# # Reworked start-up schedule of the ViT tower kernel: row 1's scaling split across engines, PE warm-up products, and reordered early convolution, table and load work

A Trainium2 kernel in raw Bass, reviewed for correctness before it was run.

## The reference

~~~python
import numpy as np
import jax
import jax.numpy as jnp
def _softmax(x, axis=-1):
    return jax.nn.softmax(x, axis=axis)
def _gelu(x):
    return jax.nn.gelu(x, approximate=True)
def _silu(x):
    return jax.nn.silu(x)
def _sigmoid(x):
    return jax.nn.sigmoid(x)
def _layernorm(x, axis=-1, eps=1e-05):
    m = jnp.mean(x, axis=axis, keepdims=True)
    v = jnp.var(x, axis=axis, keepdims=True)
    return (x - m) / jnp.sqrt(v + eps)
def _scatter_add(tgt, idx, src, axis=0):
    return tgt.at[idx].add(src)
def _segment_sum(src, seg, n):
    return jax.ops.segment_sum(src, seg, n)
kernel_name = 'mk_vit_tower_cls_d1_tok_img512_r4_086c2f'
def setup_inputs(seed: int=0):
    np.random.seed(seed)
    _w = jnp.asarray
    def _rec_inputs():
        import jax
        import jax.numpy as jnp
        _rk = jax.random.key(seed)
        x = -0.000190493 + 0.999948 * jax.random.normal(jax.random.fold_in(_rk, 1), (64, 2, 104, 104), jnp.float32)
        cls_tok = 0.02 * jax.random.normal(jax.random.fold_in(_rk, 5), (1, 1, 128), jnp.float32)
        return (x, cls_tok)
    x, cls_tok = _rec_inputs()
    def _L0_tok_setup():
        import jax, jax.numpy as jnp
        import numpy as np
        HP = 4
        PATCH = 8
        EPS = 1e-07
        def _shifts(x):
            h, w = (x.shape[2], x.shape[3])
            pad2 = ((0, 0), (0, 0))
            left_up = jnp.pad(x[:, :, HP:, :w - HP], pad2 + ((0, HP), (HP, 0)))
            right_up = jnp.pad(x[:, :, HP:, HP:], pad2 + ((0, HP), (0, HP)))
            left_down = jnp.pad(x[:, :, :h - HP, :w - HP], pad2 + ((HP, 0), (HP, 0)))
            right_down = jnp.pad(x[:, :, :h - HP, HP:], pad2 + ((HP, 0), (0, HP)))
            return (left_up, right_up, left_down, right_down)
        key = jax.random.key(seed)
        k1, k2, k3, k4 = jax.random.split(key, 4)
        B, C, S = (128, 2, 104)
        embed_dim = 128
        x = jax.random.normal(k1, (B, C, S, S), dtype=jnp.float32)
        gamma = 1.0 + 0.05 * jax.random.normal(k2, (10, S, S), dtype=jnp.float32)
        beta = 0.05 * jax.random.normal(k3, (10, S, S), dtype=jnp.float32)
        W = 0.02 * jax.random.normal(k4, (embed_dim, 10, PATCH, PATCH), dtype=jnp.float32)
        b = jnp.zeros((embed_dim,), dtype=jnp.float32)
        return {'x': x, 'gamma': gamma, 'beta': beta, 'W': W, 'b': b}
    _L0_tok_all = _L0_tok_setup()
    _L0_tok_in = {k: v for k, v in _L0_tok_all.items() if k in ('gamma', 'beta', 'W', 'b')}
    del _L0_tok_all
    def _L0_attn_setup():
        import jax, jax.numpy as jnp
        import numpy as np
        from jax import lax
        B, T, D = (16, 1024, 128)
        LR = 0.01
        key = jax.random.key(seed)
        k1, k2, k3, k4 = jax.random.split(key, 4)
        scale = 1.0 / jnp.sqrt(jnp.float32(D))
        return {'x': jax.random.normal(k1, (B, T, D), dtype=jnp.float32), 'Wq': jax.random.normal(k2, (D, D), dtype=jnp.float32) * scale, 'Wk': jax.random.normal(k3, (D, D), dtype=jnp.float32) * scale, 'Wv': jax.random.normal(k4, (D, D), dtype=jnp.float32) * scale, 'memory0': jnp.zeros((D, D), dtype=jnp.float32)}
    _L0_attn_all = _L0_attn_setup()
    _L0_attn_in = {k: v for k, v in _L0_attn_all.items() if k in ('Wq', 'Wk', 'Wv', 'memory0')}
    del _L0_attn_all
    def _L0_ffn_setup():
        import jax, jax.numpy as jnp
        import numpy as np
        MARK_AX = 0
        OP_MUL = 1
        OPCODE_BASE = 2
        ALU_LO, ALU_HI = (64, 80)
        AX_CARRY_LO, AX_CARRY_HI = (96, 112)
        OUTPUT_LO, OUTPUT_HI = (128, 144)
        NIB_A, NIB_B, RESULT, OP_START = (0, 1, 2, 3)
        GE_DIM = 160
        N_POS = 8
        N_LAYERS = 7
        OPCODE = 27
        def _decode_nibble(x16):
            return jnp.argmax(x16 > 0.5, axis=-1).astype(x16.dtype)
        key = jax.random.key(seed)
        k1, k2, k3 = jax.random.split(key, 3)
        x_bd = jax.random.uniform(k1, (4, 2048, 128), dtype=jnp.float32)
        W = jax.random.normal(k2, (N_LAYERS, GE_DIM, GE_DIM), dtype=jnp.float32) * 0.05
        b = jax.random.normal(k3, (N_LAYERS, GE_DIM), dtype=jnp.float32) * 0.01
        return {'x_bd': x_bd, 'W': W, 'b': b}
    _L0_ffn_all = _L0_ffn_setup()
    _L0_ffn_in = {k: v for k, v in _L0_ffn_all.items() if k in ('W', 'b')}
    del _L0_ffn_all
    return {'x': x, 'cls_tok': cls_tok, 'L0_tok_gamma': _L0_tok_in['gamma'], 'L0_tok_beta': _L0_tok_in['beta'], 'L0_tok_W': _L0_tok_in['W'], 'L0_tok_b': _L0_tok_in['b'], 'L0_attn_Wq': _L0_attn_in['Wq'], 'L0_attn_Wk': _L0_attn_in['Wk'], 'L0_attn_Wv': _L0_attn_in['Wv'], 'L0_attn_memory0': _L0_attn_in['memory0'], 'L0_ffn_W': _L0_ffn_in['W'], 'L0_ffn_b': _L0_ffn_in['b']}
def reference(x, cls_tok, L0_tok_gamma, L0_tok_beta, L0_tok_W, L0_tok_b, L0_attn_Wq, L0_attn_Wk, L0_attn_Wv, L0_attn_memory0, L0_ffn_W, L0_ffn_b):
    import jax
    import jax.numpy as jnp
    def _L0_tok_ref(x, gamma, beta, W, b):
        import jax, jax.numpy as jnp
        import numpy as np
        HP = 4
        PATCH = 8
        EPS = 1e-07
        def _shifts(x):
            h, w = (x.shape[2], x.shape[3])
            pad2 = ((0, 0), (0, 0))
            left_up = jnp.pad(x[:, :, HP:, :w - HP], pad2 + ((0, HP), (HP, 0)))
            right_up = jnp.pad(x[:, :, HP:, HP:], pad2 + ((0, HP), (0, HP)))
            left_down = jnp.pad(x[:, :, :h - HP, :w - HP], pad2 + ((HP, 0), (HP, 0)))
            right_down = jnp.pad(x[:, :, :h - HP, HP:], pad2 + ((HP, 0), (0, HP)))
            return (left_up, right_up, left_down, right_down)
        lu, ru, ld, rd = _shifts(x)
        concat = jnp.concatenate((x, lu, ru, ld, rd), axis=1)
        mean = jnp.mean(concat, axis=(1, 2, 3), keepdims=True)
        var = jnp.var(concat, axis=(1, 2, 3), keepdims=True)
        normed = (concat - mean) * jax.lax.rsqrt(var + EPS)
        normed = normed * gamma[None] + beta[None]
        y = jax.lax.conv_general_dilated(normed, W, window_strides=(PATCH, PATCH), padding='VALID', dimension_numbers=('NCHW', 'OIHW', 'NCHW'))
        y = y + b[None, :, None, None]
        B, E = (y.shape[0], y.shape[1])
        y = y.reshape(B, E, -1).transpose(0, 2, 1)
        return y
    def _L0_attn_ref(x, Wq, Wk, Wv, memory0):
        import jax, jax.numpy as jnp
        import numpy as np
        from jax import lax
        B, T, D = (16, 1024, 128)
        LR = 0.01
        q = jnp.einsum('btd,ed->bte', x, Wq)
        k = jnp.einsum('btd,ed->bte', x, Wk)
        v = jnp.einsum('btd,ed->bte', x, Wv)
        qT = jnp.swapaxes(q, 0, 1)
        kT = jnp.swapaxes(k, 0, 1)
        vT = jnp.swapaxes(v, 0, 1)
        def step(S, qkv):
            qt, kt, vt = qkv
            S = S + LR * jnp.einsum('bd,be->de', vt, kt)
            out = jnp.einsum('de,be->bd', S, qt)
            return (S, out)
        _, outs = lax.scan(step, memory0, (qT, kT, vT))
        return jnp.swapaxes(outs, 0, 1)
    def _L0_ffn_ref(x_bd, W, b):
        import jax, jax.numpy as jnp
        import numpy as np
        MARK_AX = 0
        OP_MUL = 1
        OPCODE_BASE = 2
        ALU_LO, ALU_HI = (64, 80)
        AX_CARRY_LO, AX_CARRY_HI = (96, 112)
        OUTPUT_LO, OUTPUT_HI = (128, 144)
        NIB_A, NIB_B, RESULT, OP_START = (0, 1, 2, 3)
        GE_DIM = 160
        N_POS = 8
        N_LAYERS = 7
        OPCODE = 27
        def _decode_nibble(x16):
            return jnp.argmax(x16 > 0.5, axis=-1).astype(x16.dtype)
        B, S, D = x_bd.shape
        mask = (x_bd[..., MARK_AX] >= 0.5) & (x_bd[..., OP_MUL] >= 0.5)
        a_lo = _decode_nibble(x_bd[..., ALU_LO:ALU_LO + 16])
        a_hi = _decode_nibble(x_bd[..., ALU_HI:ALU_HI + 16])
        b_lo = _decode_nibble(x_bd[..., AX_CARRY_LO:AX_CARRY_LO + 16])
        b_hi = _decode_nibble(x_bd[..., AX_CARRY_HI:AX_CARRY_HI + 16])
        op_val = x_bd[..., OPCODE_BASE + OPCODE]
        x_ge = jnp.zeros((B, S, N_POS, GE_DIM), dtype=x_bd.dtype)
        x_ge = x_ge.at[..., 0, NIB_A].set(a_lo)
        x_ge = x_ge.at[..., 1, NIB_A].set(a_hi)
        x_ge = x_ge.at[..., 0, NIB_B].set(b_lo)
        x_ge = x_ge.at[..., 1, NIB_B].set(b_hi)
        x_ge = x_ge.at[..., :, OP_START + OPCODE].set(op_val[..., None])
        h = x_ge
        for i in range(N_LAYERS):
            h = jnp.einsum('bspd,ed->bspe', h, W[i]) + b[i]
            if i < N_LAYERS - 1:
                h = jax.nn.relu(h)
        res_lo = jnp.clip(jnp.round(h[..., 0, RESULT]), 0, 15).astype(jnp.int32)
        res_hi = jnp.clip(jnp.round(h[..., 1, RESULT]), 0, 15).astype(jnp.int32)
        m = mask[..., None].astype(x_bd.dtype)
        add_lo = 2.0 * jax.nn.one_hot(res_lo, 16, dtype=x_bd.dtype) * m
        add_hi = 2.0 * jax.nn.one_hot(res_hi, 16, dtype=x_bd.dtype) * m
        out = x_bd.at[..., OUTPUT_LO:OUTPUT_LO + 16].add(add_lo)
        out = out.at[..., OUTPUT_HI:OUTPUT_HI + 16].add(add_hi)
        return out
    h = _L0_tok_ref(x, L0_tok_gamma, L0_tok_beta, L0_tok_W, L0_tok_b)
    h = jnp.concatenate([jnp.broadcast_to(cls_tok, (h.shape[0], 1, h.shape[2])), h], axis=1)
    h = h + _L0_attn_ref(_layernorm(h, axis=-1), L0_attn_Wq, L0_attn_Wk, L0_attn_Wv, L0_attn_memory0)
    h = h + _L0_ffn_ref(_layernorm(h, axis=-1), L0_ffn_W, L0_ffn_b)
    return h
_drawn_inputs = setup_inputs
def setup_inputs(seed=0):
    import zlib
    import numpy as np
    out = dict(_drawn_inputs(seed))
    spreads = {'L0_tok_b': (0.0, 0.1), 'L0_attn_memory0': (0.0, 0.527)}
    factors = {}
    for name, (base, spread) in spreads.items():
        noise = np.random.default_rng([zlib.crc32(name.encode()), seed]).standard_normal(out[name].shape)
        drawn = base * np.exp(spread * noise) if base else spread * noise
        out[name] = jnp.asarray(drawn.astype(out[name].dtype))
    for name, factor in factors.items():
        out[name] = (out[name] * factor).astype(out[name].dtype)
    return out
~~~

## The kernel before

This version passed the check below.

Parts that the change does not touch are left out, as marked.

~~~python
from contextlib import ExitStack
import concourse.bass as bass
from concourse import mybir
F32 = mybir.dt.float32
F32R = mybir.dt.float32r
ALU = mybir.AluOpType
ACT = mybir.ActivationFunctionType
AX = mybir.AxisListType
P = 128
B = 64
E = 128
S = 104
HALF = 4
N = S // (2 * HALF)
PATCHES = N * N
SHIFTS = 5
LR = 0.01
LN_EPS = 1e-5
TOK_EPS = 1e-7
PIXELS = 2 * SHIFTS * S * S
TILES = (PATCHES + 1) // 2
PER_GROUP = 4
GROUPS = (TILES + PER_GROUP - 1) // PER_GROUP
TOKENS = 2 * PER_GROUP
COLS = TOKENS * B
EARLY = 5
LEAD = 2
START = -LEAD * PER_GROUP
CONV_END = 71
ROW_SLOTS = 4
ROW = (N + N + 1) * B
RING = 2 * N
G_SLOTS = 10
VALUE_SLOTS = 8
STATE_SLOTS = 8
H_SLOTS = 5
H2_SLOTS = 6
OUT_SLOTS = 6
PRODUCTS = 3
TERM_ROWS = PRODUCTS * TOKENS * 2
STAT_CHUNKS = [(0, 16), (16, 16), (32, 20), (52, 16), (68, 16), (84, 12), (96, 8)]
STATS = [(0, 4, "mid", 3), (100, 4, "mid", 3), (0, 4, "edge", 2), (100, 4, "edge", 2),
         (4, 48, "edge", 3), (52, 44, "edge", 3), (96, 4, "edge", 3)] + [(4 * q, 4, "mid", 5) for q in range(1, 25) if q not in (21, 22, 23)]
SCALAR_PART, SCALAR_ROWS = 5, (84, 12)
WQ, WK, WV, MEM, IDENT, SAME = range(6)
# ... lines 46 to 49 left out
TOP, BOTTOM = 3, 1
LAST_ROW = N * (N - 1)
def pieces(g, s):
    a, z = tokens_of(g)[0], tokens_of(g)[-1] + 1
    if s == TOP + 1:
        a = max(a, N)
    if s == BOTTOM + 1:
        z = min(z, LAST_ROW)
    if a >= z:
        return []
    cuts, out = [a, z], []
    cuts[1:1] = [t for t in range(a + 1, z) if t % RING == 0 or (s == TOP and t == N)]
    for a, z in zip(cuts, cuts[1:]):
        mid = a + (z - a + 1) // 2 if z - a > 4 else z
        out += [(a, mid - a)] + ([(mid, z - mid)] if mid < z else [])
    return out
def conv_items(g):
    return [(g, s, a, n) for s in range(SHIFTS) for a, n in pieces(g, s)]
LATE_ITEMS = [item for g in range(EARLY, GROUPS) for item in conv_items(g)]
LATE_COST = [n for _, _, _, n in LATE_ITEMS]
FIRST = (2, 2, 1, 1, 1, 1, 1, 1)
def late_item_step(i):
    if i < sum(FIRST):
        return START + next(k for k in range(len(FIRST)) if i < sum(FIRST[:k + 1]))
    return int(sum(LATE_COST[sum(FIRST):i]) / sum(LATE_COST[sum(FIRST):]) * CONV_END)
ITEM_STEPS = [late_item_step(i) for i in range(len(LATE_ITEMS))]
GROUP_STEP = {g: max(st for (gi, _, _, _), st in zip(LATE_ITEMS, ITEM_STEPS) if gi == g) for g in range(EARLY, GROUPS)}
def last_group_of_row(r):
    return (N * r + N - 1) // TOKENS
TAIL = PER_GROUP * (GROUPS - 4)
BACK = 4
# ... lines 81 to 87 left out
    return affine_step(t // PER_GROUP) + 1 + t % PER_GROUP
LAST = GROUPS - 2
LAST_TILES = range(PER_GROUP * LAST, TILES)
EARLY_ROWS = 4
BY_SCALAR = ((2, 4), (3, 4), (4, 3))
BY_VECTOR = ((4, 4),)
ROW_4_TOKENS = {-7: (0, 5), -6: (5, 4), -4: (9, 4)}
EARLY_TOKENS = TOKENS * EARLY
CORNER = 3 * N
def pool_scales(r, s):
    return SHIFTS * (r - 1) + s + 1 - len([at for at in BY_SCALAR + BY_VECTOR if at <= (r, s)])
FIRST_SCALES = (-7, -5, -4, -3, -2)
def scale_step(r, s):
    if r == EARLY_ROWS:
        return FIRST_SCALES[s]
    g = last_group_of_row(r - 2)
    steps = [st for (gi, si, _, _), st in zip(LATE_ITEMS, ITEM_STEPS) if gi == g and si == s]
    return 1 + max(steps)
LATE_SCALES = [(r, s, scale_step(r, s)) for r in range(EARLY_ROWS, N) for s in range(SHIFTS)
               if (r, s) not in BY_SCALAR + BY_VECTOR + ((N - 1, BOTTOM + 1),)]
def tower(nc, x_rows, x_windows, first_offsets, first_gamma, gamma, beta, weight, top_weight, last_row, smalls, bias, owners, cls_tok,
          out, parked):
    with ExitStack() as ctx:
        def sb(name, shape, dtype=F32):
            return ctx.enter_context(nc.sbuf_tensor(name, shape, dtype))
        def pb(name):
            return ctx.enter_context(nc.psum_tensor(name, [P, 512], F32))
        def sem(name):
            return ctx.enter_context(nc.semaphore(name))
# ... lines 117 to 218 left out
        cls_t_ready = sem("cls_t_ready")
        columns_done = sem("columns_done")
        columns_ready = sem("columns_ready")
        tables_done = sem("tables_done")
        table_high_ready = sem("table_high_ready")
        table_low_ready = sem("table_low_ready")
        terms_zero = sem("terms_zero")
        stats_step = sem("stats_step")
        sums_ready = sem("sums_ready")
        scalar_sums_ready = sem("scalar_sums_ready")
        image_sums_done = sem("image_sums_done")
        image_var_ready = sem("image_var_ready")
        image_power_ready = sem("image_power_ready")
        scale_parts_step = sem("scale_parts_step")
        scale_cols_zero = sem("scale_cols_zero")
        scale_cols_ready = sem("scale_cols_ready")
        scale_rows_done = sem("scale_rows_done")
        own_scales_ready = sem("own_scales_ready")
        scaled_first = sem("scaled_first")
        scaled_rows = sem("scaled_rows")
        scaled_by_scalar = sem("scaled_by_scalar")
        scaled_by_vector = sem("scaled_by_vector")
        corner_scaled = sem("corner_scaled")
        owners_in = sem("owners_in")
        owners_zero = sem("owners_zero")
        picks_ready = sem("picks_ready")
        picked = sem("picked")
        early_rows_ready = sem("early_rows_ready")
        conv_step = sem("conv_step")
# ... lines 248 to 309 left out
        def banks_of(t):
            g = t // PER_GROUP
            if g == LAST - 1:
                return turn_ps, conv_ps[0]
            if g == LAST:
                return conv_ps[1], vr_ps
            return (second_ps, None) if g > LAST else (first_ps, second_ps)
        def ln2_col(t):
            return t if t < PER_GROUP else t + 1
        def ln2_cols(g):
            return ln2_col(ln2_tiles(g)[0]), ln2_col(ln2_tiles(g)[-1]) + (2 if g == 0 else 1)
        def last_cols(part):
            return (ln2_col(LAST_TILES[0]), ln2_col(LAST_TILES[3])) if part == 0 else (ln2_col(LAST_TILES[3]), ln2_col(TILES - 1) + 1)
        def last_part(buf, part):
            at = PER_GROUP + 3 * part
            return buf[:, LAST + BACK, at:at + 3 - part]
        def wait_scaled(eng, s, a, n):
            last = (a + n - 1) // N
            if a // N == 0:
                eng.wait_ge(scaled_first, s + 1)
            if a + n - 1 == CORNER:
                eng.wait_ge(corner_scaled, s + 1)
                last -= 1
            if (last, s) in BY_SCALAR:
                eng.wait_ge(scaled_by_scalar, BY_SCALAR.index((last, s)) + 1)
            elif (last, s) in BY_VECTOR:
                eng.wait_ge(scaled_by_vector, 1)
            elif last > 0:
                eng.wait_ge(scaled_rows, pool_scales(last, s))
        def wait_group(eng, g):
            if g < EARLY:
                eng.wait_ge(g_whole, g + 1)
            else:
                eng.wait_ge(g_ready, g + 1)
        def tile_of(buf, slots, t):
            at = (t % PER_GROUP) * E
            return buf[t // PER_GROUP % slots][:, at:at + E]
        def scale_shift(eng, r, s):
            offsets = (r if s < 3 else r - 1) % ROW_SLOTS
            right = N + (s - 1) % 2
            window = rows[:, r % ROW_SLOTS, 0:N] if s == 0 else rows[:, offsets, right:right + N]
            skip = 1 if r * N == CORNER else 0
            gains = gam_first[:, s] if r == 0 else gam[:, s, r * N + skip:r * N + N]
            if (r, s) == (N - 1, BOTTOM):
                gains = bottom[:, E:E + N]
            at = r % 2 * N
            return eng.tensor_tensor(scaled[:, s, at + skip:at + N], window[:, skip:N],
                                     gains.unsqueeze(2).to_broadcast([P, N - skip, B]), ALU.mult)
        block = ctx.enter_context(nc.Block())
        @block.sync
        def _(sp):
            def load_row(r):
                if r >= ROW_SLOTS:
                    sp.wait_ge(scaled_rows, pool_scales(r - 3, SHIFTS - 1))
                    sp.wait_ge(scaled_by_scalar, len([at for at in BY_SCALAR if at[0] <= r - 3]))
                    if r - 3 >= EARLY_ROWS:
                        sp.wait_ge(scaled_by_vector, 1)
                    if r - 3 >= CORNER // N:
                        sp.wait_ge(corner_scaled, SHIFTS)
                sp.dma_start(rows[:, r % ROW_SLOTS], x_windows[:, r]).then_inc(row_in[r % ROW_SLOTS], 16)
            def load_images(i):
                row, count = STAT_CHUNKS[i]
                sp.dma_start(images[:, row:row + count], x_rows[:, row:row + count]).then_inc(images_in[i], 16)
            def store(g):
                sp.wait_ge(result_ready, g + 1)
                if g in (LAST - 2, LAST - 1):
                    sp.wait_ge(pool_finished, g - LAST + 3)
                count = len(tiles_of(g))
                block_of = result[g % OUT_SLOTS].rearrange("p (k e) -> p k e", e=E)
                for half in range(2):
                    sp.dma_start(out[:, bass.ds(1 + TOKENS * g + half, count, 2)],
                                 block_of[half * B:half * B + B, 0:count]).then_inc(stored[g % OUT_SLOTS], 16)
            sp.dma_start(gam_first[:], first_gamma).then_inc(first_gamma_in, 16)
            sp.dma_start(rows[:, 0, 0:N], x_windows[:, 0, 0:N]).then_inc(row_in[0], 16)
            sp.dma_start(wt[:], weight).then_inc(weight_in, 16)
            sp.dma_start(rows[:, 0, N:2 * N + 1], x_windows[:, 0, N:2 * N + 1]).then_inc(first_right_in, 16)
            sp.dma_start(rows[:, ROW_SLOTS - 1, N:2 * N], first_offsets).then_inc(first_offsets_in, 16)
            sp.dma_start(top_wt[:], top_weight).then_inc(top_in, 16)
            sp.dma_start(gam[:], gamma).then_inc(gamma_in, 16)
            load_row(1)
            sp.dma_start(bet[:], beta).then_inc(beta_in, 16)
            sp.dma_start(small[:], smalls).then_inc(small_in, 16)
            load_images(0)
            load_images(1)
            load_row(2)
            load_images(2)
            load_images(3)
            load_images(4)
            load_images(5)
            load_images(6)
            sp.wait_ge(scaled_first, TOP + 1)
            load_row(3)
            load_row(4)
            for blk in range(2):
                count = P if blk == 0 else PATCHES - P
                sp.wait_ge(table_low_ready, blk + 1)
                sp.dma_start(parked[blk * P:blk * P + count], term_parts[0:count, blk].bitcast(F32)).then_inc(terms_parked, 16)
            sp.wait_ge(terms_zero, 1)
            sp.wait_ge(terms_parked, 32)
            full = PATCHES // TOKENS
            for prod, part in enumerate((0, 1, 0)):
                at, src = prod * 2 * TOKENS, parked[EARLY_TOKENS:full * TOKENS, :, part].rearrange("(g j) k e -> (j k) g e", j=TOKENS)
                sp.dma_start(terms[at:at + 2 * TOKENS, EARLY:full].bitcast(F32), src).then_inc(terms_in, 16)
                sp.dma_start(terms[at:at + 2, full].bitcast(F32), parked[full * TOKENS, :, part]).then_inc(terms_in, 16)
            next_row = 5
            for t in range(START, TAIL):
                if t == 0:
                    sp.dma_start(bottom[:], last_row).then_inc(bottom_in, 16)
                while next_row < N and (next_row - 3 < EARLY_ROWS or scale_step(next_row - 3, SHIFTS - 1) < t):
                    load_row(next_row)
                    next_row += 1
                for g in range(GROUPS):
# ... lines 422 to 439 left out
        def _(pe):
            def conv(item):
                g, s, a, n = item
                if s == 0 and a == tokens_of(g)[0] and g >= 2:
# ... lines 444 to 446 left out
                held = wt[:, s]
                if s == TOP and a < N:
                    pe.wait_ge(top_in, 16)
                    held = top_wt[:]
                if s == BOTTOM and a >= LAST_ROW:
                    pe.wait_ge(bottom_in, 16)
                    held = bottom[:, 0:E]
                last = pe.matmul(conv_ps[g % 2][:, at:at + n * B], held, scaled[:, s, a % RING:a % RING + n],
                                 start=first, stop=(g < EARLY and s >= TOP and (s == SHIFTS - 1 or a < N)), skip_group_check=True)
                if a + n == tokens_of(g)[-1] + 1:
                    last.then_inc(conv_step, 2 if (g, s) == (0, TOP) else 1)
                    if s == SHIFTS - 1 and g >= EARLY:
                        pe.wait_ge(terms_in, 16 * 2 * PRODUCTS)
                        cols = len(tokens_of(g)) * B
                        pe.matmul(conv_ps[g % 2][:, 0:cols], terms[:, g], own_scales[:, 0:cols], start=False, stop=True,
                                  skip_group_check=True).then_inc(group_done, 1)
            def conv_shifts(g, a, z):
                for item in conv_items(g):
                    if a <= item[1] < z:
                        conv(item)
            def late_conv(t, half):
                share = [i for i, st in enumerate(ITEM_STEPS) if st == t]
                mid = (len(share) + 1) // 2
                for i in share[:mid] if half == 0 else share[mid:]:
                    conv(LATE_ITEMS[i])
            def early(g):
                if g > 2:
                    pe.wait_ge(g_whole, g - 1)
                pe.matmul(early_bank(g)[:, 0:COLS], terms[:, g], own_scales[:], start=True, stop=True).then_inc(early_terms, 1)
            def turn(g):
                wait_group(pe, g)
# ... lines 478 to 483 left out
            def vr(t):
                g, at = t // PER_GROUP, (t % PER_GROUP) * E
                pe.wait_ge(low_ready, g + 1)
                if t == 1:
                    pe.wait_ge(g_whole, EARLY)
                if t in LAST_TILES[2:4]:
                    pe.wait_ge(state_ready, states_to(TAIL + 3))
# ... lines 491 to 495 left out
            def products(g):
                tiles = tiles_of(g)
                pe.wait_ge(vr_ready, tile_no(tiles[-1]))
                for t in tiles:
# ... lines 500 to 503 left out
                    if t < TILES - 1:
                        second = pe.matmul(second_bank[:, at:at + E], values[B:P, slot, 0], values[B:P, slot, 1], start=True,
                                           stop=True, skip_group_check=True)
                first.then_inc(first_done, len(tiles))
                if tiles[-1] < TILES - 1:
                    second.then_inc(second_done, len(tiles))
# ... lines 510 to 559 left out
                pe.wait_ge(h2_ready, tile_no(TAIL - 1))
                reads(g)
                products(LAST)
                pe.wait_ge(state_ready, states_to(TAIL + 7))
                reads(g + 1)
                vr(TAIL + 12)
                products(LAST + 1)
                reads(LAST)
                reads(LAST + 1)
            pe.wait_ge(weight_in, 16)
            conv_shifts(0, 0, SHIFTS)
            pe.wait_ge(gamma_in, 16)
            pe.wait_ge(beta_in, 16)
            for kind, table in enumerate((bet, gam)):
                for i in range(SHIFTS):
                    last = pe.matmul(turn_ps[:, kind * PATCHES:kind * PATCHES + PATCHES], wt[:, i], table[:, i], start=(i == 0),
                                     stop=(i == SHIFTS - 1), skip_group_check=True)
            last.then_inc(columns_done, 1)
            pe.wait_ge(small_in, 16)
            pe.wait_ge(centered, 3)
            pe.matmul(out_ps[:, 0:E], wk_c[:], wq_c[:], start=True, stop=True, skip_group_check=True)
            pe.matmul(out_ps[:, E:2 * E], center[:], small[:, WV], start=True, stop=True,
                      skip_group_check=True).then_inc(products_done, 1)
            pe.matmul(first_ps[:, 0:E], wq_c[:], small[:, MEM], start=True, stop=False, skip_group_check=True)
            pe.wait_ge(columns_ready, 2)
            for blk, ps in enumerate((turn_ps, second_ps)):
                count = P if blk == 0 else PATCHES - P
                for kind in range(2):
                    last = pe.transpose(ps[0:count, kind * E:kind * E + E], columns[:, kind, blk * P:blk * P + count], small[:, IDENT])
                last.then_inc(tables_done, 1)
            conv_shifts(1, 0, SHIFTS)
            pe.wait_ge(cls_t_ready, 1)
            pe.wait_ge(w_vr_ready, 2)
            pe.matmul(vr_ps[:, 0:2 * E], cls_t[:], w_vr[:], start=True, stop=True).then_inc(vr_done, 1)
            pe.wait_ge(table_low_ready, 2)
            pe.wait_ge(picks_ready, 2)
            for g in range(EARLY):
                to = turn_ps[0:TERM_ROWS, g * E:g * E + E] if g < PER_GROUP else second_ps[0:TERM_ROWS, 0:E]
                for kind in range(2):
                    for part in range(2):
                        last = pe.matmul(to, picks[:, g, kind, part],
                                         term_parts[0:EARLY_TOKENS, 0, kind, part], start=(kind == 0 and part == 0),
                                         stop=(kind == 1 and part == 1), skip_group_check=True)
            last.then_inc(picked, 1)
            conv_shifts(2, 0, SHIFTS)
            pe.wait_ge(vr_ready, 1)
            pe.matmul(first_ps[:, 0:E], values[:, VALUE_SLOTS - 1, 0], values[:, VALUE_SLOTS - 1, 1], start=False,
                      stop=True, skip_group_check=True).then_inc(cls_state_done, 1)
            conv_shifts(3, 0, SHIFTS)
            pe.wait_ge(sums_ready, 2)
            pe.wait_ge(w_low_ready, 1)
            pe.wait_ge(scalar_sums_ready, 3)
            pe.matmul(out_ps[:, 2 * E:2 * E + 2], small[:, SAME], sums[:], start=True, stop=False, skip_group_check=True)
            pe.matmul(out_ps[:, 2 * E:2 * E + 2], small[:, SAME], scalar_sums[:], start=False, stop=True,
                      skip_group_check=True).then_inc(image_sums_done, 1)
            conv_shifts(EARLY - 1, 0, 2)
            pe.wait_ge(scale_cols_ready, 1)
            pe.matmul(out_ps[:, 0:B], scale_cols[:], small[:, IDENT, 0:B], start=True,
                      stop=True).then_inc(scale_rows_done, 1)
            conv_shifts(EARLY - 1, 2, 4)
            pe.wait_ge(own_scales_ready, 1)
            pe.wait_ge(early_rows_ready, 1)
            early(0)
            pe.wait_ge(state_ready, 1)
            early(1)
            early(2)
            conv_shifts(EARLY - 1, 4, SHIFTS)
            pe.matmul(out_ps[:, 0:E], cls_t[:], state[:, STATE_SLOTS - 1, 1], start=True,
                      stop=True).then_inc(out_done, 1)
            for t in range(START, TAIL):
                step(t)
            tail()
        @block.scalar
        def _(act):
            def group_out(g):
                cols = len(tokens_of(g)) * B
                if g < EARLY:
                    act.wait_ge(conv_step, SHIFTS * (g + 1))
                else:
                    act.wait_ge(group_done, g - EARLY + 1)
                if g >= G_SLOTS:
                    act.wait_ge(out_done, tile_no(tiles_of(g - G_SLOTS)[-1]))
                act.copy(g_t[:, g % G_SLOTS, 0:cols], conv_ps[g % 2][:, 0:cols]).then_inc(g_ready, 1)
            def scale_token(t, s):
                r, j = t // N, t % N
                window = rows[:, r % ROW_SLOTS, j] if s == 0 else rows[
                    :, (r if s < 3 else r - 1) % ROW_SLOTS, N + (s - 1) % 2 + j]
                return act.activation(scaled[:, s, t % RING], window, ACT.Identity, scale=gam[:, s, t:t + 1])
            def scale_here(r, s):
# ... lines 649 to 651 left out
            def scale_part(r, s, j):
                act.wait_ge(row_in[r % ROW_SLOTS], 16 * (r // ROW_SLOTS + 1))
                act.wait_ge(gamma_in, 16)
                act.wait_ge(conv_step, SHIFTS * last_group_of_row(r - 2) + s + 1)
                return scale_token(r * N + j, s)
# ... lines 657 to 759 left out
            act.dma_start(bias_col[:], bias.rearrange("(e o) -> e o", o=1)).then_inc(owners_in, 16)
            act.wait_ge(zeros_ready, 1)
            act.copy(terms[:], zeros[:].unsqueeze(1).to_broadcast([P, GROUPS, E])).then_inc(terms_zero, 1)
            act.wait_ge(cls_in, 32)
            act.wait_ge(cls_padded, 1)
            act.copy(cls_t[:, B:P], cls_col[:].to_broadcast([P, B])).then_inc(cls_t_ready, 1)
            act.wait_ge(small_in, 16)
            act.wait_ge(ones_ready, 1)
# ... lines 768 to 773 left out
            act.wait_ge(owners_in, 32)
            act.wait_ge(columns_done, 1)
            act.activation(columns[:, 0], turn_ps[:, 0:PATCHES], ACT.Identity, bias=bias_col[:]).then_inc(columns_ready, 1)
            act.copy(columns[:, 1], turn_ps[:, PATCHES:2 * PATCHES]).then_inc(columns_ready, 1)
            for blk, ps in enumerate((turn_ps, second_ps)):
                count = P if blk == 0 else PATCHES - P
                act.wait_ge(tables_done, blk + 1)
                act.copy(term_parts[0:count, blk, :, 0],
                         ps[0:count, 0:2 * E].rearrange("p (k e) -> p k e", e=E)).then_inc(table_high_ready, 1)
            act.wait_ge(products_done, 1)
            act.copy(w_vr[:, 0:E], out_ps[:, 0:E]).then_inc(w_vr_ready, 1)
# ... lines 785 to 793 left out
            act.copy(terms[0:TERM_ROWS, 0:PER_GROUP], turn_ps[0:TERM_ROWS].rearrange("p (g e) -> p g e", e=E))
            act.copy(terms[0:TERM_ROWS, PER_GROUP], second_ps[0:TERM_ROWS, 0:E]).then_inc(early_rows_ready, 1)
            scale_here(2, 4)
            group_out(2)
# ... lines 798 to 808 left out
            act.mul(scalar_sums[:, 1:2], scalar_sums[:, 1:2], float(SHIFTS)).then_inc(scalar_sums_ready, 1)
            act.wait_ge(row_in[CORNER // N], 16)
            for s in range(SHIFTS):
                act.wait_ge(conv_step, SHIFTS * last_group_of_row(0) + s + 1)
                scale_token(CORNER, s).then_inc(corner_scaled, 1)
            group_out(3)
            act.wait_ge(image_power_ready, 1)
            act.copy(scale_cols[:, 0:TERM_ROWS].rearrange("p (r k) -> p r k", k=2),
                     moments[:, 5:7].unsqueeze(1).to_broadcast([P, TERM_ROWS // 2, 2])).then_inc(scale_cols_ready, 1)
            scale_here(3, 4)
            group_out(4)
# ... lines 820 to 823 left out
        def _(dve):
# ... lines 825 to 854 left out
            def ln1_variance(tiles, to):
                a, z = tiles[0] + 1, tiles[-1] + 2
                dve.wait_ge(ln1_mv_ready, min(tiles[0] // PER_GROUP, LAST) + 2)
                dve.tensor_scalar(to, ln1_mv[:, a:z, 1], powers[:, 10:11], moments[:, 3:4], ALU.add,
                                  ALU.mult).then_inc(ln1_var_ready, 1)
            def add_out(t):
                g, at, a = t // PER_GROUP, (t % PER_GROUP) * E, P if t < TILES - 1 else B
# ... lines 862 to 865 left out
                dve.scalar_tensor_tensor(tile_of(h2, H2_SLOTS, t)[0:a], bank[0:a, at:at + E], rho_of(t)[0:a],
                                         tile_of(h, H_SLOTS, t)[0:a], ALU.mult, ALU.add).then_inc(h2_ready, 1)
            def ln2_stats_of(t):
                if TAIL <= t < LAST_TILES[0]:
# ... lines 870 to 897 left out
            def ln2_affine(g, part=0):
# ... lines 899 to 905 left out
                dve.scalar_tensor_tensor(ln2_shift[:, a:z], ln2_mv[:, a:z, 0], -1.0, roots, ALU.mult,
                                         ALU.mult).then_inc(ln2_affine_ready, 1)
            def step(t):
                g, i = t // PER_GROUP, t % PER_GROUP
# ... lines 910 to 942 left out
                if t == -2:
                    for r, s in BY_VECTOR:
                        dve.wait_ge(row_in[r % ROW_SLOTS], 16 * (r // ROW_SLOTS + 1))
                        dve.wait_ge(gamma_in, 16)
                        dve.wait_ge(conv_step, SHIFTS * last_group_of_row(r - 2) + s + 1)
                        scale_shift(dve, r, s).then_inc(scaled_by_vector, 1)
                for k in range(GROUPS):
                    if affine_step(k) == t:
                        ln2_affine(k)
            def tail():
# ... lines 953 to 1028 left out
                finish_here(LAST_TILES[3]).then_inc(last_three_ready, 1)
            dve.memset(zeros[:], 0.0).then_inc(zeros_ready, 1)
            dve.memset(cls_t[:], 0.0).then_inc(cls_padded, 1)
            dve.memset(cls_h[0:B], 0.0)
# ... lines 1033 to 1038 left out
            dve.memset(powers[:, 11:12], -1.0 / E).then_inc(ones_ready, 1)
            dve.wait_ge(zeros_ready, 1)
            dve.tensor_copy(picks[:].rearrange("p g k a r -> p (g k a) r"), zeros[0:EARLY_TOKENS, 0:TERM_ROWS].unsqueeze(
                1).to_broadcast([EARLY_TOKENS, 4 * EARLY, TERM_ROWS])).then_inc(picks_ready, 1)
            dve.wait_ge(first_gamma_in, 16)
            dve.wait_ge(row_in[0], 16)
            for s in range(TOP + 1):
                if s == 1:
                    dve.wait_ge(first_right_in, 16)
                if s == TOP:
                    dve.wait_ge(first_offsets_in, 16)
                scale_shift(dve, 0, s).then_inc(scaled_first, 1)
            dve.wait_ge(small_in, 16)
            for i, w in enumerate((WQ, WK)):
                dve.bn_stats(w_stats[:, i], small[:, w]).then_inc(weight_stats_done, 1)
            dve.wait_ge(weight_stats_done, 2)
            for i in range(2):
                dve.bn_aggr(w_mv[:, i], w_stats[:, i]).then_inc(weight_means_ready, 1)
            dve.wait_ge(weight_means_ready, 2)
            dve.tensor_scalar(w_minus[:], w_mv[:, :, 0], -1.0, None, ALU.mult).then_inc(weight_means_ready, 1)
            dve.wait_ge(cls_in, 32)
            dve.bn_stats(ln1_stats[:, 0], cls_h[:]).then_inc(ln1_stats_ready, 1)
# ... lines 1061 to 1064 left out
            dve.wait_ge(picks_ready, 1)
            for kind in range(2):
                for prod, part in enumerate((0, 1, 0)):
                    at = prod * 2 * TOKENS + kind
                    last = dve.tensor_copy(picks[:, :, kind, part, at:at + 2 * TOKENS - 1:2],
                                           small[0:EARLY_TOKENS, IDENT, 0:EARLY_TOKENS].rearrange("p (g j) -> p g j", j=TOKENS))
            last.then_inc(picks_ready, 1)
            for i, (row, count) in enumerate(STAT_CHUNKS):
                dve.wait_ge(images_in[i], 16)
                for j, (first, n, cols, _) in enumerate(STATS):
                    if row <= first + n - 1 < row + count:
                        part = images[:, first:first + n]
                        if cols == "mid":
                            part = part[:, :, HALF:S - HALF]
                        else:
                            part = part.rearrange("p r (g q) -> p r g q", q=HALF)[:, :, 0:S // HALF:S // HALF - 1]
                        last_stats = dve.bn_stats(stats[:, 2 * j:2 * j + 2].rearrange("p a b -> p (a b)"), part)
                if i == 1:
                    dve.wait_ge(w_high_ready, 1)
                    dve.tensor_tensor(w_low[:, 0:E], out_ps[:, 0:E], w_high[:, 0:E], ALU.subtract)
                    dve.scalar_tensor_tensor(w_low[:, E:2 * E], out_ps[:, E:2 * E], LR, w_high[:, E:2 * E], ALU.mult,
                                             ALU.subtract).then_inc(w_low_ready, 1)
                    for blk, ps in enumerate((turn_ps, second_ps)):
                        m = P if blk == 0 else PATCHES - P
                        dve.wait_ge(table_high_ready, blk + 1)
                        dve.tensor_tensor(term_parts[0:m, blk, :, 1], ps[0:m, 0:2 * E].rearrange("p (k e) -> p k e", e=E),
                                          term_parts[0:m, blk, :, 0], ALU.subtract).then_inc(table_low_ready, 1)
            last_stats.then_inc(stats_step, 1)
            dve.wait_ge(stats_step, 1)
            dve.wait_ge(consts_ready, 2)
            dve.tensor_tensor(stat_tmp[:, 0], stats[:, :, 1], stat_w[:, 0], ALU.mult)
            dve.tensor_tensor(weighted, stats[:, :, 2], stat_w[:, 1], ALU.mult).then_inc(stats_step, 1)
            dve.wait_ge(stats_step, 2)
            dve.tensor_reduce(sums[:, 0:1], stat_tmp[:, 0], AX.X, ALU.add).then_inc(sums_ready, 1)
            dve.tensor_tensor(stat_tmp[:, 1], stats[:, :, 1], stat_tmp[:, 0], ALU.mult).then_inc(stats_step, 1)
            dve.wait_ge(stats_step, 3)
            dve.tensor_tensor(stat_tmp[:, 0], weighted, stat_tmp[:, 1], ALU.add).then_inc(stats_step, 1)
# ... lines 1102 to 1104 left out
            dve.wait_ge(image_sums_done, 1)
            dve.tensor_scalar(moments[:, 0:1], both[:, 0:1], 1.0 / PIXELS ** 2, None, ALU.mult).then_inc(stats_step, 1)
            dve.tensor_scalar(moments[:, 6:7], both[:, 0:1], -1.0 / PIXELS, None, ALU.mult).then_inc(stats_step, 1)
            dve.wait_ge(stats_step, 5)
            dve.tensor_scalar(moments[:, 2:3], both[:, 0:1], moments[:, 0:1], TOK_EPS, ALU.mult,
                              ALU.subtract).then_inc(stats_step, 1)
            dve.wait_ge(stats_step, 7)
            dve.scalar_tensor_tensor(moments[:, 3:4], both[:, 1:2], 1.0 / PIXELS, moments[:, 2:3], ALU.mult,
                                     ALU.subtract).then_inc(image_var_ready, 1)
            scale_rows = out_ps[:, 0:B]
            a, z = 4 * TOKENS, TERM_ROWS
            dve.wait_ge(scale_rows_done, 1)
            dve.tensor_copy(row_high[:], scale_rows).then_inc(scale_parts_step, 1)
            dve.wait_ge(scale_parts_step, 1)
            dve.tensor_tensor(scale_rows[a:z], scale_rows[a:z], row_high[a:z], ALU.subtract).then_inc(scale_parts_step, 1)
            dve.wait_ge(scale_parts_step, 2)
            dve.tensor_tensor(own_scales[:].rearrange("p (j b) -> p j b", b=B),
                              scale_rows.unsqueeze(1).to_broadcast([P, TOKENS, B]),
                              own[:].unsqueeze(2).to_broadcast([P, TOKENS, B]),
                              ALU.mult).then_inc(own_scales_ready, 1)
            whole(0)
            whole(1)
            whole(2)
            for t in range(START, TAIL):
                step(t)
            tail()
        @block.gpsimd
        def _(pool):
            def scale(r, s):
                if s == 0:
                    pool.wait_ge(row_in[r % ROW_SLOTS], 16 * (r // ROW_SLOTS + 1))
                if r >= 2:
                    pool.wait_ge(conv_step, SHIFTS * last_group_of_row(r - 2) + s + 1)
                if (r, s) == (N - 1, BOTTOM):
                    pool.wait_ge(bottom_in, 16)
                scale_shift(pool, r, s).then_inc(scaled_rows, 2 if (r, s) == (N - 1, BOTTOM) else 1)
            def low(g):
                pool.wait_ge(high_ready, g + 1)
                pool.tensor_tensor(low_of(g), g_t[:, g % G_SLOTS, 0:len(tiles_of(g)) * E], high_of(g),
                                   ALU.subtract).then_inc(low_ready, 1)
            def power(g):
                back, cols = g - BACK, PER_GROUP
                pool.wait_ge(ln1_var_ready, g + 2)
                if back >= 0:
                    pool.wait_ge(ln2_var_ready, back + 1)
# ... lines 1150 to 1200 left out
            last.then_inc(consts_ready, 1)
            pool.wait_ge(gamma_in, 16)
            for r in range(1, EARLY_ROWS):
                for s in range(SHIFTS):
# ... lines 1205 to 1217 left out
def kernel(x, cls_tok, L0_tok_gamma, L0_tok_beta, L0_tok_W, L0_tok_b, L0_attn_Wq, L0_attn_Wk, L0_attn_Wv,
# ... lines 1219 to 1248 left out
    arrays = {
# ... lines 1250 to 1260 left out
        "owners": np.tile(np.repeat(np.eye(TOKENS, dtype=np.float32), 2, axis=0), (PRODUCTS, 1)),
# ... lines 1262 to 1265 left out
    for name, a in arrays.items():
        in_map[name] = np.ascontiguousarray(a)
        args.append(nc.dram_tensor(name, in_map[name].shape, F32, kind="ExternalInput").ap())
    args.append(nc.dram_tensor("out", (B, PATCHES + 1, E), F32, kind="ExternalOutput").ap())
    args.append(nc.dram_tensor("parked", (PATCHES, 2, 2, E), F32, kind="Internal").ap())
# ... lines 1271 to 1273 left out
~~~

## The change

The change shortens the start-up phase by letting the PE begin convolving sooner and by filling its gaps. Vector scales row 0 in two token ranges, so group 0 can start after eight tokens. Vector also scales the first three tokens of row 1, so group 1 no longer waits for GpSimd. The PE runs zero products for warm-up, interleaves the gamma and beta tables with group 1, and runs group 4 half by half around the image statistics. It issues the first two items of group 5 before the early terms, and row 3's load and the low table parts move earlier.

~~~diff
--- before.py
+++ after.py
@@ -66,9 +66,10 @@
 def conv_items(g):
     return [(g, s, a, n) for s in range(SHIFTS) for a, n in pieces(g, s)]
 LATE_ITEMS = [item for g in range(EARLY, GROUPS) for item in conv_items(g)]
 LATE_COST = [n for _, _, _, n in LATE_ITEMS]
-FIRST = (2, 2, 1, 1, 1, 1, 1, 1)
+AHEAD = 2
+FIRST = (4, 2, 1, 1, 1, 1, 1, 1)
 def late_item_step(i):
     if i < sum(FIRST):
         return START + next(k for k in range(len(FIRST)) if i < sum(FIRST[:k + 1]))
     return int(sum(LATE_COST[sum(FIRST):i]) / sum(LATE_COST[sum(FIRST):]) * CONV_END)
@@ -93,8 +94,9 @@
 BY_VECTOR = ((4, 4),)
 ROW_4_TOKENS = {-7: (0, 5), -6: (5, 4), -4: (9, 4)}
 EARLY_TOKENS = TOKENS * EARLY
 CORNER = 3 * N
+SECOND = 2 * TOKENS
 def pool_scales(r, s):
     return SHIFTS * (r - 1) + s + 1 - len([at for at in BY_SCALAR + BY_VECTOR if at <= (r, s)])
 FIRST_SCALES = (-7, -5, -4, -3, -2)
 def scale_step(r, s):
@@ -234,8 +236,9 @@
         scale_cols_ready = sem("scale_cols_ready")
         scale_rows_done = sem("scale_rows_done")
         own_scales_ready = sem("own_scales_ready")
         scaled_first = sem("scaled_first")
+        scaled_second = sem("scaled_second")
         scaled_rows = sem("scaled_rows")
         scaled_by_scalar = sem("scaled_by_scalar")
         scaled_by_vector = sem("scaled_by_vector")
         corner_scaled = sem("corner_scaled")
@@ -325,16 +328,18 @@
             return buf[:, LAST + BACK, at:at + 3 - part]
         def wait_scaled(eng, s, a, n):
             last = (a + n - 1) // N
             if a // N == 0:
-                eng.wait_ge(scaled_first, s + 1)
+                eng.wait_ge(scaled_first, s + 1 if a < TOKENS else TOP + 1 + s + 1)
             if a + n - 1 == CORNER:
                 eng.wait_ge(corner_scaled, s + 1)
                 last -= 1
             if (last, s) in BY_SCALAR:
                 eng.wait_ge(scaled_by_scalar, BY_SCALAR.index((last, s)) + 1)
             elif (last, s) in BY_VECTOR:
                 eng.wait_ge(scaled_by_vector, 1)
+            elif 0 < last and a + n <= SECOND:
+                eng.wait_ge(scaled_second, s + 1)
             elif last > 0:
                 eng.wait_ge(scaled_rows, pool_scales(last, s))
         def wait_group(eng, g):
             if g < EARLY:
@@ -343,19 +348,19 @@
                 eng.wait_ge(g_ready, g + 1)
         def tile_of(buf, slots, t):
             at = (t % PER_GROUP) * E
             return buf[t // PER_GROUP % slots][:, at:at + E]
-        def scale_shift(eng, r, s):
+        def scale_shift(eng, r, s, first=0, stop=N):
             offsets = (r if s < 3 else r - 1) % ROW_SLOTS
             right = N + (s - 1) % 2
             window = rows[:, r % ROW_SLOTS, 0:N] if s == 0 else rows[:, offsets, right:right + N]
-            skip = 1 if r * N == CORNER else 0
-            gains = gam_first[:, s] if r == 0 else gam[:, s, r * N + skip:r * N + N]
+            skip = 1 if r * N == CORNER else first
+            gains = gam_first[:, s, skip:stop] if r == 0 else gam[:, s, r * N + skip:r * N + stop]
             if (r, s) == (N - 1, BOTTOM):
                 gains = bottom[:, E:E + N]
             at = r % 2 * N
-            return eng.tensor_tensor(scaled[:, s, at + skip:at + N], window[:, skip:N],
-                                     gains.unsqueeze(2).to_broadcast([P, N - skip, B]), ALU.mult)
+            return eng.tensor_tensor(scaled[:, s, at + skip:at + stop], window[:, skip:stop],
+                                     gains.unsqueeze(2).to_broadcast([P, stop - skip, B]), ALU.mult)
         block = ctx.enter_context(nc.Block())
         @block.sync
         def _(sp):
             def load_row(r):
@@ -365,8 +370,10 @@
                     if r - 3 >= EARLY_ROWS:
                         sp.wait_ge(scaled_by_vector, 1)
                     if r - 3 >= CORNER // N:
                         sp.wait_ge(corner_scaled, SHIFTS)
+                if r == ROW_SLOTS:
+                    sp.wait_ge(scaled_second, SHIFTS)
                 sp.dma_start(rows[:, r % ROW_SLOTS], x_windows[:, r]).then_inc(row_in[r % ROW_SLOTS], 16)
             def load_images(i):
                 row, count = STAT_CHUNKS[i]
                 sp.dma_start(images[:, row:row + count], x_rows[:, row:row + count]).then_inc(images_in[i], 16)
@@ -394,12 +401,12 @@
             load_row(2)
             load_images(2)
             load_images(3)
             load_images(4)
+            sp.wait_ge(scaled_first, 2 * (TOP + 1))
+            load_row(3)
             load_images(5)
             load_images(6)
-            sp.wait_ge(scaled_first, TOP + 1)
-            load_row(3)
             load_row(4)
             for blk in range(2):
                 count = P if blk == 0 else PATCHES - P
                 sp.wait_ge(table_low_ready, blk + 1)
@@ -463,10 +470,14 @@
             def conv_shifts(g, a, z):
                 for item in conv_items(g):
                     if a <= item[1] < z:
                         conv(item)
+            def conv_fifth(a, z):
+                items = conv_items(EARLY - 1)
+                for item in (items[0::2] + items[1::2])[a:z]:
+                    conv(item)
             def late_conv(t, half):
-                share = [i for i, st in enumerate(ITEM_STEPS) if st == t]
+                share = [i for i, st in enumerate(ITEM_STEPS) if st == t and i >= AHEAD]
                 mid = (len(share) + 1) // 2
                 for i in share[:mid] if half == 0 else share[mid:]:
                     conv(LATE_ITEMS[i])
             def early(g):
@@ -565,17 +576,28 @@
                 vr(TAIL + 12)
                 products(LAST + 1)
                 reads(LAST)
                 reads(LAST + 1)
+            def zero_products(count):
+                for _ in range(count):
+                    pe.matmul(vr_ps[:, 0:PER_GROUP * E], zeros[:], zeros[:].unsqueeze(1).to_broadcast([P, PER_GROUP, E]),
+                              start=True, stop=True, skip_group_check=True)
+            pe.wait_ge(zeros_ready, 1)
+            zero_products(3)
             pe.wait_ge(weight_in, 16)
-            conv_shifts(0, 0, SHIFTS)
-            pe.wait_ge(gamma_in, 16)
-            pe.wait_ge(beta_in, 16)
-            for kind, table in enumerate((bet, gam)):
+            conv_shifts(0, 0, 1)
+            zero_products(1)
+            conv_shifts(0, 1, SHIFTS)
+            def table_columns(kind, table):
                 for i in range(SHIFTS):
                     last = pe.matmul(turn_ps[:, kind * PATCHES:kind * PATCHES + PATCHES], wt[:, i], table[:, i], start=(i == 0),
                                      stop=(i == SHIFTS - 1), skip_group_check=True)
-            last.then_inc(columns_done, 1)
+                return last
+            pe.wait_ge(gamma_in, 16)
+            table_columns(1, gam)
+            conv_shifts(1, 0, 2)
+            pe.wait_ge(beta_in, 16)
+            table_columns(0, bet).then_inc(columns_done, 1)
             pe.wait_ge(small_in, 16)
             pe.wait_ge(centered, 3)
             pe.matmul(out_ps[:, 0:E], wk_c[:], wq_c[:], start=True, stop=True, skip_group_check=True)
             pe.matmul(out_ps[:, E:2 * E], center[:], small[:, WV], start=True, stop=True,
@@ -586,9 +608,9 @@
                 count = P if blk == 0 else PATCHES - P
                 for kind in range(2):
                     last = pe.transpose(ps[0:count, kind * E:kind * E + E], columns[:, kind, blk * P:blk * P + count], small[:, IDENT])
                 last.then_inc(tables_done, 1)
-            conv_shifts(1, 0, SHIFTS)
+            conv_shifts(1, 2, SHIFTS)
             pe.wait_ge(cls_t_ready, 1)
             pe.wait_ge(w_vr_ready, 2)
             pe.matmul(vr_ps[:, 0:2 * E], cls_t[:], w_vr[:], start=True, stop=True).then_inc(vr_done, 1)
             pe.wait_ge(table_low_ready, 2)
@@ -605,26 +627,28 @@
             pe.wait_ge(vr_ready, 1)
             pe.matmul(first_ps[:, 0:E], values[:, VALUE_SLOTS - 1, 0], values[:, VALUE_SLOTS - 1, 1], start=False,
                       stop=True, skip_group_check=True).then_inc(cls_state_done, 1)
             conv_shifts(3, 0, SHIFTS)
+            conv_fifth(0, 4)
             pe.wait_ge(sums_ready, 2)
             pe.wait_ge(w_low_ready, 1)
             pe.wait_ge(scalar_sums_ready, 3)
             pe.matmul(out_ps[:, 2 * E:2 * E + 2], small[:, SAME], sums[:], start=True, stop=False, skip_group_check=True)
             pe.matmul(out_ps[:, 2 * E:2 * E + 2], small[:, SAME], scalar_sums[:], start=False, stop=True,
                       skip_group_check=True).then_inc(image_sums_done, 1)
-            conv_shifts(EARLY - 1, 0, 2)
+            conv_fifth(4, 9)
             pe.wait_ge(scale_cols_ready, 1)
             pe.matmul(out_ps[:, 0:B], scale_cols[:], small[:, IDENT, 0:B], start=True,
                       stop=True).then_inc(scale_rows_done, 1)
-            conv_shifts(EARLY - 1, 2, 4)
+            conv_fifth(9, 10)
+            for item in LATE_ITEMS[0:AHEAD]:
+                conv(item)
             pe.wait_ge(own_scales_ready, 1)
             pe.wait_ge(early_rows_ready, 1)
             early(0)
             pe.wait_ge(state_ready, 1)
             early(1)
             early(2)
-            conv_shifts(EARLY - 1, 4, SHIFTS)
             pe.matmul(out_ps[:, 0:E], cls_t[:], state[:, STATE_SLOTS - 1, 1], start=True,
                       stop=True).then_inc(out_done, 1)
             for t in range(START, TAIL):
                 step(t)
@@ -1046,9 +1070,15 @@
                 if s == 1:
                     dve.wait_ge(first_right_in, 16)
                 if s == TOP:
                     dve.wait_ge(first_offsets_in, 16)
-                scale_shift(dve, 0, s).then_inc(scaled_first, 1)
+                scale_shift(dve, 0, s, 0, TOKENS).then_inc(scaled_first, 1)
+            for s in range(TOP + 1):
+                scale_shift(dve, 0, s, TOKENS).then_inc(scaled_first, 1)
+            dve.wait_ge(gamma_in, 16)
+            dve.wait_ge(row_in[1], 16)
+            for s in range(SHIFTS):
+                scale_shift(dve, 1, s, 0, SECOND - N).then_inc(scaled_second, 1)
             dve.wait_ge(small_in, 16)
             for i, w in enumerate((WQ, WK)):
                 dve.bn_stats(w_stats[:, i], small[:, w]).then_inc(weight_stats_done, 1)
             dve.wait_ge(weight_stats_done, 2)
@@ -1078,18 +1108,19 @@
                             part = part[:, :, HALF:S - HALF]
                         else:
                             part = part.rearrange("p r (g q) -> p r g q", q=HALF)[:, :, 0:S // HALF:S // HALF - 1]
                         last_stats = dve.bn_stats(stats[:, 2 * j:2 * j + 2].rearrange("p a b -> p (a b)"), part)
+                if i == 0:
+                    for blk, ps in enumerate((turn_ps, second_ps)):
+                        m = P if blk == 0 else PATCHES - P
+                        dve.wait_ge(table_high_ready, blk + 1)
+                        dve.tensor_tensor(term_parts[0:m, blk, :, 1], ps[0:m, 0:2 * E].rearrange("p (k e) -> p k e", e=E),
+                                          term_parts[0:m, blk, :, 0], ALU.subtract).then_inc(table_low_ready, 1)
                 if i == 1:
                     dve.wait_ge(w_high_ready, 1)
                     dve.tensor_tensor(w_low[:, 0:E], out_ps[:, 0:E], w_high[:, 0:E], ALU.subtract)
                     dve.scalar_tensor_tensor(w_low[:, E:2 * E], out_ps[:, E:2 * E], LR, w_high[:, E:2 * E], ALU.mult,
                                              ALU.subtract).then_inc(w_low_ready, 1)
-                    for blk, ps in enumerate((turn_ps, second_ps)):
-                        m = P if blk == 0 else PATCHES - P
-                        dve.wait_ge(table_high_ready, blk + 1)
-                        dve.tensor_tensor(term_parts[0:m, blk, :, 1], ps[0:m, 0:2 * E].rearrange("p (k e) -> p k e", e=E),
-                                          term_parts[0:m, blk, :, 0], ALU.subtract).then_inc(table_low_ready, 1)
             last_stats.then_inc(stats_step, 1)
             dve.wait_ge(stats_step, 1)
             dve.wait_ge(consts_ready, 2)
             dve.tensor_tensor(stat_tmp[:, 0], stats[:, :, 1], stat_w[:, 0], ALU.mult)
@@ -1132,13 +1163,15 @@
         def _(pool):
             def scale(r, s):
                 if s == 0:
                     pool.wait_ge(row_in[r % ROW_SLOTS], 16 * (r // ROW_SLOTS + 1))
+                    if r == 1:
+                        pool.wait_ge(scaled_second, SHIFTS)
                 if r >= 2:
                     pool.wait_ge(conv_step, SHIFTS * last_group_of_row(r - 2) + s + 1)
                 if (r, s) == (N - 1, BOTTOM):
                     pool.wait_ge(bottom_in, 16)
-                scale_shift(pool, r, s).then_inc(scaled_rows, 2 if (r, s) == (N - 1, BOTTOM) else 1)
+                scale_shift(pool, r, s, SECOND - N if r == 1 else 0).then_inc(scaled_rows, 2 if (r, s) == (N - 1, BOTTOM) else 1)
             def low(g):
                 pool.wait_ge(high_ready, g + 1)
                 pool.tensor_tensor(low_of(g), g_t[:, g % G_SLOTS, 0:len(tiles_of(g)) * E], high_of(g),
                                    ALU.subtract).then_inc(low_ready, 1)
~~~

## The check

The check is the build for the chip, then a run in the instruction-level simulator with its race detector on. The run must end, and the outputs must be finite and agree with the reference within bounds. The ways it can end:

A. it passes
B. a data race: two accesses to the same memory (SBUF, PSUM or DRAM) that nothing orders, a PSUM bank conflict among them
C. a semaphore race: a wait that different increments can meet, or an increment or clear that is not ordered with a wait and can change what the wait sees
D. deadlock or hang: instructions wait on each other for ever, whether the build finds the cycle, the simulator stops, or the run times out
E. NaN or inf turns up in an output or on the way
F. wrong values: finite, but they differ from the reference by more than the check allows
G. a read of memory that was never written or still holds another tile's data, or an access out of bounds
H. the build refuses the kernel: no space, an operand or instruction that the hardware rules do not allow, or a check of the builder such as low-precision accumulation
I. the chip stops the program with an error

## The review, before the run

**Row 0 and row 1 scaling.** `scaled_first` now receives 4 + 4 increments from one engine.
- Group 0 pieces end by token 8 and wait for `s + 1`.
- Group 1 pieces in row 0 start at 8, 11 or 12 and wait for `TOP + 1 + s + 1`, which is 5..8. This matches the second loop. s = 4 has no row-0 piece.
- Pieces (12,4) and (13,3) end at 16, so `a + n <= SECOND` selects `scaled_second`, `s + 1`. Vector writes tokens 13..15 and GpSimd writes 16..25, which are disjoint slots.
- Group 2 starts at 16 and needs only GpSimd's part. `pool_scales(1, s)` is still s + 1.
- Slices agree: 8, 5, 3 and 10 tokens in output, window and gains alike.

**Row buffers.**
- `load_row(3)` overwrites `first_offsets`. Its readers are both s = 3 halves, covered by `2 * (TOP + 1)` = 8.
- `load_row(4)` overwrites slot 0, which row 1 also reads for s = 3, 4. GpSimd is covered by `scaled_rows` ≥ 5 and Vector by `scaled_second` ≥ 5.
- `load_row(5)` follows in SP order, so it inherits that wait.
- Vector waits for `first_right_in`, `gamma_in` and `row_in[1]` before row 1.
- SP's earlier wait depends only on loads already issued, so moving images 5 and 6 behind it closes no cycle.

**Ring reuse.** Rows 2 and 3 and the corner token overwrite slots only after `conv_step`. PE reached those counts after waiting on Vector's increments, so write, read and overwrite are ordered.

**Group 4 order.** `conv_items(4)` has ten items: (32,4) and (36,4) for each shift.
- The new order is all of the first half, then all of the second. `conv_step` is incremented by the (36,4) items in shift order, so 21..25 keep their meaning.
- The bank is cleared once by the first item. The second half finds clear bits, overwrites, then accumulates. A stop followed by start=False already occurs in group 1.
- The waits on scaled tokens are GpSimd's row 2, scalar (2,4) and the corner. ACT scales the corner before it needs `image_power_ready`, and PE issues the image sums before the corner-dependent items. No cycle.

**Group 5 ahead.** Items (40,4) and (44,4) at s = 0 need `scaled_rows` ≥ 10: 5 + 4 + 1, GpSimd's first row-3 scale. That scale waits for `conv_step` 16, already issued.
- `conv_ps[1]` needs group 3 evacuated. ACT does `group_out(3)` before `scale_cols`, which PE has already waited for.
- `late_conv` skips `i < AHEAD`, so nothing runs twice. `early` waits on `state_ready` and `early_rows_ready`, which points to the turn, first and second banks, not `conv_ps`.

**Steps.** FIRST sums to 12: two items run ahead and two at step -8.
- Group 5 ends at -3; group 6 starts at -2 and ends at 3. Item 11 (52,4) at -1 needs row 4 s = 0, scaled at -7.
- GpSimd's (5,0) moves to step 0, needs `conv_step` 31 from PE step -1, and row 5 is loaded at START.
- Group 5's last item waits for `terms_in`, which SP issues before its loop. ACT's `group_out(5)` at -3 has the same phase as group 7's before.

**PSUM.** The zero products fill `vr_ps` with start and stop, long before its first real use. `zeros` is guarded by `zeros_ready`. In `turn_ps`, gamma completes before beta's start clears bits; data survive, and ACT reads after `columns_done`. 338 columns fit.

**Vector's table subtraction at i == 0.** It needs PE transposes and ACT copies. These depend on the weight means and centring, which come before the statistics loop, and the visible code ties nothing there to `w_low`.

**Least trust.** The hidden step bodies that use `GROUP_STEP`, and the hidden GpSimd lines between row scales, could hold an order dependence. The stride-0 fp32 moving operand is a small build risk.

Numerics are unchanged: same products, and the same order of shifts for every token.

A 90%, B 3%, C 1%, D 3%, E 0.5%, F 1%, G 0.5%, H 1%, I 0%.

Forecast: A.

## The result

The version passed the check. It also gave the right result on a Trainium2 chip.

## Which parts matter

Each of these was run through the same check:

- the change without its part at lines 569 to 609 (from `pe.wait_ge(weight_in, 16)`) of the kernel before: gave wrong values ("output 0 (64, 170, 128): relative error 9.822e-02 (under 2e-2 is asked for); farthest at (2, 34, 26): -115.5127182006836 for 129.65103149414062")
- the change without its part at lines 615 to 1050 (from `conv_shifts(EARLY - 1, 0, 2)`) of the kernel before: deadlocked ("DeadlockException: Deadlock detected! / simulate(): machine quiescent with 34 timeline(s) still parked — deadlock: /   core 0 I-1859: parked on SemWait { wait: SyncWait { sync_type: semaphore, id: 142, ant_name: Some("columns_done"), wait_mode: sem_ge_imm, wait_value: Some(1), wait_reg: None }, receive_overhead_ns: 8 }")
- the change without its part at lines 1082 to 1140 (from `if i == 1:`) of the kernel before: failed with a data race ("RaceCondition: Single-core race (core 0) / WRITE(scaled) without proper synchronization with prior op WRITE(scaled) which is DVE instruction #20, but this WRITE is only synchronized with DVE instructions through #0. / Prior Instruction I-2703 : DVE TensorTensor wait:S[row_in1]>=16 out=[dt.float32@scaled_set+832:[[8320, 128], [1, 192]]] in=[dt.float32@rows_set+1728:[[6912, 128], [1, 192]], dt.float32@gam_set+13:[[845, 128], [1, 3], [0, 64]]] op=AluOpType.mult  update:S[scaled_second]++1")

## Why

The riskiest change is that row 1 of `scaled` now has two writers.
- Vector writes tokens 13 to 15 with `scale_shift(dve, 1, s, 0, SECOND - N)`. GpSimd starts at token 16 with `SECOND - N if r == 1 else 0`, so the two ranges are disjoint. GpSimd also waits for `scaled_second` at `SHIFTS`.
- The run that undid the part from `if i == 1:` restored GpSimd's old whole-row write and removed that wait. It failed on `WRITE(scaled)`.
- The named DVE write starts at element 832, which is 13 × 64, and spans 192, which is 3 × 64. That is `scaled[:, 0, 13:16]`, the s = 0 trip.
- Range and wait were removed together, so the run does not say which one alone is enough. By the code, disjoint ranges need no order between the two first writes. The wait alone with the whole range is not run.

The second place is the count on `scaled_first`.
- Vector now gives 4 + 4 increments. Group 1's row-0 pieces wait for `TOP + 1 + s + 1`, so the first piece, (8,4) at s = 0, needs 5.
- The run that restored the single loop at Vector gives only 4. It also dropped Vector's row-1 loop, so nothing raises `scaled_second` there, and it undid PE code that comes after the stop described here. In PE order the stream is `conv_shifts(0, 1, SHIFTS)`, `table_columns(1, gam)`, `conv_shifts(1, 0, 2)`, then `table_columns(0, bet).then_inc(columns_done, 1)`.
- PE therefore stops at `conv_shifts(1, 0, 2)`, before the increment. The only `columns_done` wait shown is ScalarE's `act.wait_ge(columns_done, 1)`, which matches the parked wait in the message. That PE is the holder is inferred from these counts; the printed text does not name it.

The third place is group 4's ten items, which `conv_fifth(0, 4)`, `conv_fifth(4, 9)` and `conv_fifth(9, 10)` cover exactly once.
- The order is (32,4) for five shifts, then (36,4) for five shifts. Only (36,4) raises `conv_step`.
- The insertion before `pe.wait_ge(sums_ready, 2)` lies inside lines 569 to 609, so that variant lost `conv_fifth(0, 4)`. These are the (32,4) items for s = 0 to 3. The lost items raise no semaphore, so nothing hung. The s = 0 one is the group's first item, which the review takes as the one that clears the bank; `first` is set in lines left out. If so, the six items left add onto group 2's sums in `conv_ps[0]`, and the (36,4) half is wrong as well.
- The farthest error was at output row 34. With the class token in row 0, that is token 33, inside the lost half. A slice off by one that dropped a (32,4) item would have the same kind of effect, while a dropped (36,4) item would also take away a `conv_step` increment; neither is run.

The two items of group 5 issued ahead are balanced in the same way. `LATE_ITEMS[0:AHEAD]` issues them, and `i >= AHEAD` keeps `late_conv` from repeating them. Dropping the guard would issue them twice; that is not run.

In PSUM, gamma's five products in `turn_ps` finish before beta's `start=True`. The PSUM page of the Trainium skill says that such a start clears status bits and not data, so gamma's columns survive. ScalarE reads both after `columns_done`.

For the row buffers, `load_row(3)` replaces the first-row offsets in that slot. `sp.wait_ge(scaled_first, 2 * (TOP + 1))` covers both Vector halves that read them. Keeping the old `TOP + 1` would have let the load pass the second s = 3 read; that is not run.

The evidence does not isolate the zero products, the gamma-before-beta order, the move of the low table parts to `i == 0`, the new `FIRST`, or the load order. They hold in the full passing run only. Undoing them was mixed with other edits or not tried, and the step bodies are partly left out above.

## On a chip

The stated result is that this version also gave the right values on a Trainium2 chip, so correctness there does not rest on the simulator alone. Whether the zero products raise the PE clock in time is not shown: the TensorE page of the Trainium skill says sustained activity releases the clock gate, but no timing is printed.

## The review in hindsight

The forecast was right. The deciding steps were the counts: 4 + 4 increments on `scaled_first` against waits of 5 to 8, and tokens 13..15 against 16..25 as disjoint slots. The third was that `conv_step` rises only on the (36,4) items, so group 4 could be reordered without shifting any count.

The partial runs bear out these places. Without Vector's second half of row 0 and its row-1 part the run deadlocks, a whole-row GpSimd write without the wait races, and four lost items of group 4 give wrong values, the farthest at token 33.

The small build risk it named, the stride-0 fp32 moving operand, did not materialise. One thing was left unworked: the review did not ask whether `pool.wait_ge(scaled_second, SHIFTS)` is needed once the ranges are disjoint, or whether `load_row(4)`'s own wait adds anything. GpSimd raises `scaled_rows` only after that wait, so `load_row(4)` is already covered through `scaled_rows`. As the code stands this is redundancy and not a fault; without GpSimd's wait, `load_row(4)`'s own wait would be what covers Vector's reads.

## What to carry to other kernels

When one engine's write is split between two engines, or into two ranges on one engine, change the ranges, the counts and every reader's wait together: here, restoring one side alone gave a race or a deadlock. When a fixed list of accumulating products is cut into slices across a program, check that the slices cover each item exactly once. Items that raise no semaphore can vanish without a hang and show up only as wrong values.
